# First-sequence ordering in the Mamba phase: chunk groups, time steps, block decays and state copy across TensorE, VectorE and GpSimd

A Trainium2 kernel in raw Bass, reviewed for correctness before it was run.

## The reference

~~~python
import numpy as np
import jax
import jax.numpy as jnp
def _softmax(x, axis=-1):
    return jax.nn.softmax(x, axis=axis)
def _gelu(x):
    return jax.nn.gelu(x, approximate=True)
def _silu(x):
    return jax.nn.silu(x)
def _sigmoid(x):
    return jax.nn.sigmoid(x)
def _layernorm(x, axis=-1, eps=1e-05):
    m = jnp.mean(x, axis=axis, keepdims=True)
    v = jnp.var(x, axis=axis, keepdims=True)
    return (x - m) / jnp.sqrt(v + eps)
def _scatter_add(tgt, idx, src, axis=0):
    return tgt.at[idx].add(src)
def _segment_sum(src, seg, n):
    return jax.ops.segment_sum(src, seg, n)
kernel_name = 'mk_macaron_d1_jaxref_r8_5b4eb3'
def setup_inputs(seed: int=0):
    np.random.seed(seed)
    _w = jnp.asarray
    def _L0_attn_setup():
        import jax, jax.numpy as jnp
        import numpy as np
        import math
        D_MODEL = 128
        EXPAND = 2
        D_INNER = EXPAND * D_MODEL
        HEADDIM = 16
        NHEADS = D_INNER // (HEADDIM * 2)
        D_STATE = 16
        NGROUPS = 1
        D_CONV = 4
        CHUNK = 32
        D_IN_PROJ = D_INNER + 2 * NGROUPS * D_STATE + NHEADS
        CONV_DIM = D_INNER // 2 + 2 * NGROUPS * D_STATE
        def _segsum(x):
            T = x.shape[-1]
            cs = jnp.cumsum(x, axis=-1)
            seg = cs[..., :, None] - cs[..., None, :]
            mask = jnp.tril(jnp.ones((T, T), dtype=bool))
            return jnp.where(mask, seg, -jnp.inf)
        def _ssd(X, Adt, B, C, chunk):
            b, l, h, p = X.shape
            c = l // chunk
            n = B.shape[-1]
            X = X.reshape(b, c, chunk, h, p)
            A = Adt.reshape(b, c, chunk, h).transpose(0, 3, 1, 2)
            B = B.reshape(b, c, chunk, n)
            C = C.reshape(b, c, chunk, n)
            A_cs = jnp.cumsum(A, axis=-1)
            Lmat = jnp.exp(_segsum(A))
            Y_diag = jnp.einsum('bcln,bcsn,bhcls,bcshp->bclhp', C, B, Lmat, X)
            decay_states = jnp.exp(A_cs[..., -1:] - A_cs)
            states = jnp.einsum('bcln,bhcl,bclhp->bchpn', B, decay_states, X)
            init = jnp.zeros_like(states[:, :1])
            states_cat = jnp.concatenate([init, states], axis=1)
            A_last = jnp.pad(A_cs[..., -1], ((0, 0), (0, 0), (1, 0)))
            decay_chunk = jnp.exp(_segsum(A_last))
            new_states = jnp.einsum('bhzc,bchpn->bzhpn', decay_chunk, states_cat)
            states_in = new_states[:, :-1]
            out_decay = jnp.exp(A_cs)
            Y_off = jnp.einsum('bcln,bchpn,bhcl->bclhp', C, states_in, out_decay)
            return (Y_diag + Y_off).reshape(b, l, h, p)
        def _forward(u, W_in, conv_w, conv_b, dt_bias, A_log, Dskip, ln_w, ln_b, W_out):
            b, l, _ = u.shape
            zxbcdt = jnp.einsum('bld,ed->ble', u, W_in)
            half = D_INNER // 2
            z = zxbcdt[..., :half]
            xBC = zxbcdt[..., half:half + CONV_DIM]
            dt = zxbcdt[..., half + CONV_DIM:]
            dt = jax.nn.softplus(dt + dt_bias)
            xBC_ncl = xBC.transpose(0, 2, 1)
            xBC_ncl = jax.lax.conv_general_dilated(xBC_ncl, conv_w, window_strides=(1,), padding=[(D_CONV - 1, 0)], feature_group_count=CONV_DIM, dimension_numbers=('NCH', 'OIH', 'NCH'))
            xBC = jax.nn.silu(xBC_ncl.transpose(0, 2, 1) + conv_b)
            x = xBC[..., :half]
            Bm = xBC[..., half:half + NGROUPS * D_STATE]
            Cm = xBC[..., half + NGROUPS * D_STATE:]
            A = -jnp.exp(A_log)
            xh = x.reshape(b, l, NHEADS, HEADDIM)
            y = _ssd(xh * dt[..., None], A * dt, Bm, Cm, CHUNK)
            y = y + xh * Dskip[None, None, :, None]
            y = y.reshape(b, l, half)
            y = jnp.concatenate([y, z], axis=-1)
            mu = jnp.mean(y, axis=-1, keepdims=True)
            var = jnp.mean((y - mu) ** 2, axis=-1, keepdims=True)
            y = (y - mu) / jnp.sqrt(var + 1e-05) * ln_w + ln_b
            return jnp.einsum('ble,de->bld', y, W_out)
        key = jax.random.key(seed)
        ks = jax.random.split(key, 10)
        u = jax.random.normal(ks[0], (2, 256, D_MODEL), dtype=jnp.float32)
        W_in = jax.random.normal(ks[1], (D_IN_PROJ, D_MODEL), dtype=jnp.float32) / math.sqrt(D_MODEL)
        conv_w = jax.random.normal(ks[2], (CONV_DIM, 1, D_CONV), dtype=jnp.float32) / math.sqrt(D_CONV)
        conv_b = jnp.zeros((CONV_DIM,), dtype=jnp.float32)
        dt = jnp.exp(jax.random.uniform(ks[3], (NHEADS,)) * (math.log(0.1) - math.log(0.001)) + math.log(0.001))
        dt = jnp.clip(dt, 0.0001, None)
        dt_bias = (dt + jnp.log(-jnp.expm1(-dt))).astype(jnp.float32)
        A_log = jnp.log(jax.random.uniform(ks[4], (NHEADS,), minval=1.0, maxval=16.0)).astype(jnp.float32)
        Dskip = jnp.ones((NHEADS,), dtype=jnp.float32)
        ln_w = jnp.ones((D_INNER,), dtype=jnp.float32)
        ln_b = jnp.zeros((D_INNER,), dtype=jnp.float32)
        W_out = jax.random.normal(ks[5], (D_MODEL, D_INNER), dtype=jnp.float32) / math.sqrt(D_INNER)
        return {'u': u, 'W_in': W_in, 'conv_w': conv_w, 'conv_b': conv_b, 'dt_bias': dt_bias, 'A_log': A_log, 'Dskip': Dskip, 'ln_w': ln_w, 'ln_b': ln_b, 'W_out': W_out}
    _L0_attn_in = _L0_attn_setup()
    def _L0_ffn_setup():
        import jax, jax.numpy as jnp
        import numpy as np
        BEST_K = 2
        def _expert(xf, w1, w3, w2):
            return jax.nn.silu(xf @ w1) * (xf @ w3) @ w2
        key = jax.random.key(seed)
        ks = jax.random.split(key, 9)
        E, S_sh, D, H = (8, 2, 128, 64)
        B, S = (2, 256)
        w = lambda k, shape: jax.random.normal(k, shape, dtype=jnp.float32) * 0.02
        return {'x': jax.random.normal(ks[0], (B, S, D), dtype=jnp.float32), 'router_w': w(ks[1], (D, E)), 'router_b': jnp.zeros((E,), dtype=jnp.float32), 'routed_w1': w(ks[2], (E, D, H)), 'routed_w3': w(ks[3], (E, D, H)), 'routed_w2': w(ks[4], (E, H, D)), 'shared_w1': w(ks[5], (S_sh, D, H)), 'shared_w3': w(ks[6], (S_sh, D, H)), 'shared_w2': w(ks[7], (S_sh, H, D))}
    _L0_ffn_in = _L0_ffn_setup()
    _d = {'L0_attn_u': _L0_attn_in['u'], 'L0_attn_W_in': _L0_attn_in['W_in'], 'L0_attn_conv_w': _L0_attn_in['conv_w'], 'L0_attn_conv_b': _L0_attn_in['conv_b'], 'L0_attn_dt_bias': _L0_attn_in['dt_bias'], 'L0_attn_A_log': _L0_attn_in['A_log'], 'L0_attn_Dskip': _L0_attn_in['Dskip'], 'L0_attn_ln_w': _L0_attn_in['ln_w'], 'L0_attn_ln_b': _L0_attn_in['ln_b'], 'L0_attn_W_out': _L0_attn_in['W_out'], 'L0_ffn_router_w': _L0_ffn_in['router_w'], 'L0_ffn_router_b': _L0_ffn_in['router_b'], 'L0_ffn_routed_w1': _L0_ffn_in['routed_w1'], 'L0_ffn_routed_w3': _L0_ffn_in['routed_w3'], 'L0_ffn_routed_w2': _L0_ffn_in['routed_w2'], 'L0_ffn_shared_w1': _L0_ffn_in['shared_w1'], 'L0_ffn_shared_w3': _L0_ffn_in['shared_w3'], 'L0_ffn_shared_w2': _L0_ffn_in['shared_w2']}
    _x0 = _d['L0_attn_u']
    _d['L0_attn_u'] = jax.random.normal(jax.random.fold_in(jax.random.key(seed), 1), (8, 512, 128), dtype=_x0.dtype)
    del _x0
    return _d
def reference(L0_attn_u, L0_attn_W_in, L0_attn_conv_w, L0_attn_conv_b, L0_attn_dt_bias, L0_attn_A_log, L0_attn_Dskip, L0_attn_ln_w, L0_attn_ln_b, L0_attn_W_out, L0_ffn_router_w, L0_ffn_router_b, L0_ffn_routed_w1, L0_ffn_routed_w3, L0_ffn_routed_w2, L0_ffn_shared_w1, L0_ffn_shared_w3, L0_ffn_shared_w2):
    def _L0_attn_ref(u, W_in, conv_w, conv_b, dt_bias, A_log, Dskip, ln_w, ln_b, W_out):
        import jax, jax.numpy as jnp
        import numpy as np
        import math
        D_MODEL = 128
        EXPAND = 2
        D_INNER = EXPAND * D_MODEL
        HEADDIM = 16
        NHEADS = D_INNER // (HEADDIM * 2)
        D_STATE = 16
        NGROUPS = 1
        D_CONV = 4
        CHUNK = 32
        D_IN_PROJ = D_INNER + 2 * NGROUPS * D_STATE + NHEADS
        CONV_DIM = D_INNER // 2 + 2 * NGROUPS * D_STATE
        def _segsum(x):
            T = x.shape[-1]
            cs = jnp.cumsum(x, axis=-1)
            seg = cs[..., :, None] - cs[..., None, :]
            mask = jnp.tril(jnp.ones((T, T), dtype=bool))
            return jnp.where(mask, seg, -jnp.inf)
        def _ssd(X, Adt, B, C, chunk):
            b, l, h, p = X.shape
            c = l // chunk
            n = B.shape[-1]
            X = X.reshape(b, c, chunk, h, p)
            A = Adt.reshape(b, c, chunk, h).transpose(0, 3, 1, 2)
            B = B.reshape(b, c, chunk, n)
            C = C.reshape(b, c, chunk, n)
            A_cs = jnp.cumsum(A, axis=-1)
            Lmat = jnp.exp(_segsum(A))
            Y_diag = jnp.einsum('bcln,bcsn,bhcls,bcshp->bclhp', C, B, Lmat, X)
            decay_states = jnp.exp(A_cs[..., -1:] - A_cs)
            states = jnp.einsum('bcln,bhcl,bclhp->bchpn', B, decay_states, X)
            init = jnp.zeros_like(states[:, :1])
            states_cat = jnp.concatenate([init, states], axis=1)
            A_last = jnp.pad(A_cs[..., -1], ((0, 0), (0, 0), (1, 0)))
            decay_chunk = jnp.exp(_segsum(A_last))
            new_states = jnp.einsum('bhzc,bchpn->bzhpn', decay_chunk, states_cat)
            states_in = new_states[:, :-1]
            out_decay = jnp.exp(A_cs)
            Y_off = jnp.einsum('bcln,bchpn,bhcl->bclhp', C, states_in, out_decay)
            return (Y_diag + Y_off).reshape(b, l, h, p)
        def _forward(u, W_in, conv_w, conv_b, dt_bias, A_log, Dskip, ln_w, ln_b, W_out):
            b, l, _ = u.shape
            zxbcdt = jnp.einsum('bld,ed->ble', u, W_in)
            half = D_INNER // 2
            z = zxbcdt[..., :half]
            xBC = zxbcdt[..., half:half + CONV_DIM]
            dt = zxbcdt[..., half + CONV_DIM:]
            dt = jax.nn.softplus(dt + dt_bias)
            xBC_ncl = xBC.transpose(0, 2, 1)
            xBC_ncl = jax.lax.conv_general_dilated(xBC_ncl, conv_w, window_strides=(1,), padding=[(D_CONV - 1, 0)], feature_group_count=CONV_DIM, dimension_numbers=('NCH', 'OIH', 'NCH'))
            xBC = jax.nn.silu(xBC_ncl.transpose(0, 2, 1) + conv_b)
            x = xBC[..., :half]
            Bm = xBC[..., half:half + NGROUPS * D_STATE]
            Cm = xBC[..., half + NGROUPS * D_STATE:]
            A = -jnp.exp(A_log)
            xh = x.reshape(b, l, NHEADS, HEADDIM)
            y = _ssd(xh * dt[..., None], A * dt, Bm, Cm, CHUNK)
            y = y + xh * Dskip[None, None, :, None]
            y = y.reshape(b, l, half)
            y = jnp.concatenate([y, z], axis=-1)
            mu = jnp.mean(y, axis=-1, keepdims=True)
            var = jnp.mean((y - mu) ** 2, axis=-1, keepdims=True)
            y = (y - mu) / jnp.sqrt(var + 1e-05) * ln_w + ln_b
            return jnp.einsum('ble,de->bld', y, W_out)
        return _forward(u, W_in, conv_w, conv_b, dt_bias, A_log, Dskip, ln_w, ln_b, W_out)
    def _L0_ffn_ref(x, router_w, router_b, routed_w1, routed_w3, routed_w2, shared_w1, shared_w3, shared_w2):
        import jax, jax.numpy as jnp
        import numpy as np
        BEST_K = 2
        def _expert(xf, w1, w3, w2):
            return jax.nn.silu(xf @ w1) * (xf @ w3) @ w2
        B, S, D = x.shape
        T = B * S
        xf = x.reshape(T, D)
        logits = xf @ router_w + router_b
        topk_vals, topk_idx = jax.lax.top_k(logits, BEST_K)
        sparse = jnp.full_like(logits, -jnp.inf)
        sparse = sparse.at[jnp.arange(T)[:, None], topk_idx].set(topk_vals)
        gates = jax.nn.softmax(sparse, axis=-1)
        routed = jax.vmap(_expert, in_axes=(None, 0, 0, 0))(xf, routed_w1, routed_w3, routed_w2)
        routed_out = jnp.einsum('etd,te->td', routed, gates)
        shared_out = jax.vmap(_expert, in_axes=(None, 0, 0, 0))(xf, shared_w1, shared_w3, shared_w2).sum(axis=0)
        return (routed_out + shared_out).reshape(B, S, D)
    x = L0_attn_u
    x = x + 0.5 * _L0_ffn_ref(_layernorm(x, axis=-1), L0_ffn_router_w, L0_ffn_router_b, L0_ffn_routed_w1, L0_ffn_routed_w3, L0_ffn_routed_w2, L0_ffn_shared_w1, L0_ffn_shared_w3, L0_ffn_shared_w2)
    x = x + _L0_attn_ref(_layernorm(x, axis=-1), L0_attn_W_in, L0_attn_conv_w, L0_attn_conv_b, L0_attn_dt_bias, L0_attn_A_log, L0_attn_Dskip, L0_attn_ln_w, L0_attn_ln_b, L0_attn_W_out)
    x = x + 0.5 * _L0_ffn_ref(_layernorm(x, axis=-1), L0_ffn_router_w, L0_ffn_router_b, L0_ffn_routed_w1, L0_ffn_routed_w3, L0_ffn_routed_w2, L0_ffn_shared_w1, L0_ffn_shared_w3, L0_ffn_shared_w2)
    return x
_drawn_inputs = setup_inputs
def setup_inputs(seed=0):
    import zlib
    import numpy as np
    out = dict(_drawn_inputs(seed))
    spreads = {'L0_attn_conv_b': (0.0, 0.1),
     'L0_attn_Dskip': (1.0, 0.2),
     'L0_attn_ln_w': (1.0, 0.2),
     'L0_attn_ln_b': (0.0, 0.1),
     'L0_ffn_router_b': (0.0, 0.8)}
    factors = {'L0_ffn_router_w': 8.0,
     'L0_ffn_routed_w1': 8.0,
     'L0_ffn_routed_w3': 8.0,
     'L0_ffn_routed_w2': 8.0,
     'L0_ffn_shared_w1': 8.0,
     'L0_ffn_shared_w3': 8.0,
     'L0_ffn_shared_w2': 8.0}
    for name, (base, spread) in spreads.items():
        noise = np.random.default_rng([zlib.crc32(name.encode()), seed]).standard_normal(out[name].shape)
        drawn = base * np.exp(spread * noise) if base else spread * noise
        out[name] = jnp.asarray(drawn.astype(out[name].dtype))
    for name, factor in factors.items():
        out[name] = (out[name] * factor).astype(out[name].dtype)
    return out
~~~

## The kernel before

This version passed the check below.

Parts that the change does not touch are left out, as marked.

~~~python
import concourse.bass as bass
from concourse import mybir
from contextlib import ExitStack
F32 = mybir.dt.float32
F32R = mybir.dt.float32r
BF16 = mybir.dt.bfloat16
ALU = mybir.AluOpType
ACT = mybir.ActivationFunctionType
AX = mybir.AxisListType
P = 128
B, L, D = 8, 512, 128
SEQ_TILES = L // P
TILES = B * SEQ_TILES
E, H, SHARED, TOP = 8, 64, 2, 2
PAIRS = (E + SHARED) // 2
EPS = 1e-5
HEADS, HDIM, STATE, TAPS = 8, 16, 16, 4
CHUNK = 32
BLOCKS = P // CHUNK
CHUNKS = L // CHUNK
HALF = HEADS * HDIM
HGROUPS = HEADS // BLOCKS
GATE_ROWS = TOP * 2 * E
ARTANH = [1.0 / (2 * k + 1) for k in range(8)]
class Own:
# ... lines 26 to 36 left out
    def close(self):
        assert self.n == self.most, self.n
def settle(engine, sem):
    engine.sem_inc(sem, 1)
def split_mm(pe, out, w_hi, w_lo, x_hi, x_lo, start, stop):
# ... lines 42 to 50 left out
class Norm:
    def __init__(self, nc, R, ctx, tag):
        def sb(name, shape):
            return [ctx.enter_context(nc.sbuf_tensor(f"{tag}_{name}{p}", shape, F32)) for p in range(2)]
        self.X, self.mhalf, self.settled = R["X"], R["mhalf"], R["settled"]
        self.stats_of = ctx.enter_context(nc.sbuf_tensor(f"{tag}_stats", [P, SEQ_TILES, 6], F32))
        self.mv, self.ve, self.rstd, self.xn = (sb("mv", [P, SEQ_TILES, 2]), sb("ve", [P, SEQ_TILES]),
                                                sb("rstd", [P, SEQ_TILES]), sb("xn", [P, SEQ_TILES, D]))
        self.own, self.ve_ready, self.rstd_ready, self.xn_ready = (
            ctx.enter_context(nc.semaphore(f"{tag}_{n}")) for n in ("norm_own", "ve_ready", "rstd_ready", "xn_ready"))
# ... lines 61 to 66 left out
    def moments(self, dve, s, p, tiles=range(SEQ_TILES)):
        for t in tiles:
            if t == 0:
                dve.wait_ge(self.own, s * 2 + 1)
                settle(dve, self.settled)
            i = dve.bn_aggr(self.mv[p][:, t, :], self.stats_of[:, t, :])
            if t == SEQ_TILES - 1:
# ... lines 74 to 100 left out
class Gates:
    OPS = 18
# ... lines 103 to 138 left out
    def place(self):
        self.own.ready()
        N = SEQ_TILES * TOP
# ... lines 142 to 146 left out
class Routing:
    def __init__(self, nc, R, ctx, tag, norm):
        def sb(name, shape, dt=F32):
            return ctx.enter_context(nc.sbuf_tensor(f"{tag}_{name}", shape, dt))
# ... lines 151 to 162 left out
        (self.xT_ready, self.xh_ready, self.xl_ready, self.logits_ready, self.dm_ready, self.ed_ready, self.spots_ready,
         self.gate_own) = (ctx.enter_context(nc.semaphore(f"{tag}_{n}")) for n in (
# ... lines 165 to 187 left out
def ffn_phase(nc, tag, R, norm, routing, next_norm, loading, weights, signals, out_dram):
    X, ident = R["X"], R["ident"]
    with ExitStack() as ctx:
        def sb(name, shape, dt=F32):
            return ctx.enter_context(nc.sbuf_tensor(f"{tag}_{name}", shape, dt))
        def sem(name):
            return R["all_phases"].enter_context(nc.semaphore(f"{tag}_{name}"))
# ... lines 195 to 201 left out
        PT, PS, PB, PD = R["bank"][0:4]
        PG = [R["bank"][4], R["bank"][6]]
        PU = [R["bank"][5], R["bank"][7]]
# ... lines 205 to 211 left out
        ROUTED = PAIRS - 1
        CREDIT = {prod_ready: 2, hl_ready: PAIRS, down_done: PAIRS, oT_ready: 1, back_ready: 1, x_done: 1}
# ... lines 214 to 235 left out
        def _(pool):
# ... lines 237 to 250 left out
            if loading:
                loading.pool_down(pool)
            def step(s, p, first, last):
                if not first:
                    low_part(s - 1, 4)
                low_part(s, 0)
# ... lines 257 to 270 left out
        def _(act):
# ... lines 272 to 292 left out
            if loading:
                routing.x_high(act, 0, 0, PT)
                loading.scalar_weights(act)
            def step(s, p, first, last):
                silu(s, p, 0)
                if not last:
                    routing.x_high(act, s + 1, 1 - p, PT)
                if not first:
                    high_part(s - 1, 4)
                gates_out(s, p)
# ... lines 303 to 305 left out
                high_part(s, 1)
                if not first:
                    out_copy(s - 1)
                silu(s, p, 3)
# ... lines 310 to 316 left out
        def _(dve):
# ... lines 318 to 374 left out
            else:
# ... lines 376 to 379 left out
                g.place()
            def step(s, p, first, last):
                if last:
                    ahead = next_norm is not None
# ... lines 384 to 429 left out
                g.largest(1)
                if not first:
                    residual(s - 1)
                g.equal(1)
# ... lines 434 to 443 left out
                g.place()
                if first and weights:
                    weights.taps(dve)
            run_steps(dve, step)
            residual(B - 1)
        @block.tensor
        def _(pe):
# ... lines 451 to 483 left out
            if loading:
# ... lines 485 to 489 left out
                pe.wait_ge(loading.up_split, 2)
            def step(s, p, first, last):
                up(s, p, 0)
                if not last:
                    pe.wait_ge(x_done, s - 1 + CREDIT[x_done]) if not first else None
                    routing.x_turn(pe, s + 1, 1 - p, PT)
                if not first:
                    down(s - 1, 2)
                gates_turn(s, p)
                up(s, p, 1)
                if first and loading:
                    pe.wait_ge(loading.gates_spreader, 1)
                    pe.wait_ge(loading.down_split, 1)
                gates_spread(s, p, 1)
                if not first:
                    down(s - 1, 3)
                up(s, p, 2)
                if not last:
                    routing.router(pe, s + 1, 1 - p, PS)
                if not first:
                    down(s - 1, 4)
                gates_spread(s, p, 2)
                up(s, p, 3)
                if not first:
                    back(s - 1)
                down(s, 0)
# ... lines 516 to 523 left out
CONSTANTS = {}
CORE = ("ident", "mhalf", "euler", "order")
CORE_COLUMNS = P + 2 * SEQ_TILES + E
def constants():
    import numpy as np
    row = np.arange(P)
    made = {"ident": np.eye(P),
            "mhalf": np.full((P, SEQ_TILES), -0.5),
            "euler": np.full((P, SEQ_TILES), np.exp(1.0)),
            "order": np.tile(E - np.arange(E), (P, 1)),
# ... lines 534 to 554 left out
def allocate(nc, R, ins, ctx):
    def sb(name, shape, dt=F32):
        return ctx.enter_context(nc.sbuf_tensor(name, shape, dt))
    NU = PAIRS * P
    R["settled"] = ctx.enter_context(nc.semaphore("settled"))
# ... lines 560 to 568 left out
    R["bank"] = [ctx.enter_context(nc.psum_tensor(f"bank{k}", [P, 512], F32)) for k in range(8)]
class Loading:
    def __init__(self, nc, R, ins, ctx):
        NU = PAIRS * P
        self.R, self.ins = R, ins
        self.wg, self.wu, self.wd, self.wd_half = (
            ctx.enter_context(nc.sbuf_tensor(f"{n}_in", [P, NU], F32)) for n in ("wg", "wu", "wd", "wd_half"))
        (self.core_in, self.const_in, self.router_in, self.wg_in, self.wu_in, self.wd_in, self.hi_ready, self.halved,
         self.router_split, self.up_split, self.down_split, self.gates_spreader) = (
            ctx.enter_context(nc.semaphore(n)) for n in (
                "core_in", "const_in", "router_in", "wg_in", "wu_in", "wd_in", "hi_ready", "halved", "router_split",
                "up_split", "down_split", "gates_spreader"))
        self.x_loaded = [ctx.enter_context(nc.semaphore(f"x_loaded{s}")) for s in range(3)]
# ... lines 582 to 605 left out
    def scalar_weights(self, act):
        R = self.R
# ... lines 608 to 630 left out
class MambaWeights:
    def __init__(self, nc, R, ins, ctx):
        def sb(name, shape, dt=F32):
            R[name] = ctx.enter_context(nc.sbuf_tensor(name, shape, dt))
            return R[name]
        def tmp(name, shape, dt=F32):
            return ctx.enter_context(nc.sbuf_tensor(name, shape, dt))
        def sems(names):
            return [ctx.enter_context(nc.semaphore(n)) for n in names.split()]
        self.R, self.ins = R, ins
        W = TAPS * P
# ... lines 642 to 708 left out
    def vector_skip(self, dve):
        R = self.R
# ... lines 711 to 787 left out
class MambaSignals:
    def __init__(self, nc, ctx):
        def sems(names):
            return [ctx.enter_context(nc.semaphore(f"m_{n}")) for n in names.split()]
        self.tensor = sems("xT_ready dt_ready cum_ready total_ready z_ready x_ready bc_ready xt_ready bt_ready g_ready "
                           "g_spread seg0_ready seg1_ready y_ready st_ready stt_ready yoff_ready yt_ready o_ready")
        self.scalar = sems("xh_ready exp_ready decay_ready carry_ready xc_ready cb_ready e0_ready e1_ready "
                           "states_copied xb_act yT_ready")
        self.vector = sems("xl_ready neg_ready at_ready ab_ready totx_ready xdt_ready xdec_ready xb_dve bm_ready "
                           "gm_ready m0_ready m1_ready scan_done yo_ready yz_ready ve2_ready zstats_done x_done")
        self.gpsimd = sems("r0_ready r1_ready cm_ready rstd2_ready bias_added state_ready")
    @staticmethod
    def start(engine, made):
        for one in made:
            engine.sem_inc(one, 1)
def mamba_phase(nc, R, signals, norm, next_norm, next_routing, weights):
    X, bk = R["X"], R["bank"]
    with ExitStack() as ctx:
        def sb(name, shape, dt=F32):
            return ctx.enter_context(nc.sbuf_tensor(f"m_{name}", shape, dt))
        def sems(names):
            return [R["all_phases"].enter_context(nc.semaphore(f"m_{n}")) for n in names.split()]
        TH = SEQ_TILES * HEADS
        NC = BLOCKS * STATE
        PAD = TAPS - 1
# ... lines 813 to 818 left out
        ecd = [sb(f"ecd{p}", [P, 2 * TH]) for p in range(2)]
        amask, aB = sb("amask", [P, P]), sb("aB", [P, CHUNKS * HGROUPS])
        totX = sb("totX", [TH, CHUNKS])
        carry = sb("carry", [P, STATE, CHUNKS])
        xc, Cc, Bc = sb("xc", [P, L]), sb("Cc", [NC, L]), sb("Bc", [STATE, L])
        xdt, xdec = sb("xdt", [P, L]), sb("xdec", [P, L])
        XB = sb("XB", [P, SEQ_TILES, BLOCKS, HGROUPS, BLOCKS * HDIM])
        Bm, Gm = sb("Bm", [P, SEQ_TILES, BLOCKS, STATE]), sb("Gm", [P, SEQ_TILES, P])
        a_parts = [sb(f"a_{k}", [P, CHUNKS * HGROUPS], F32R) for k in ("hi", "lo")]
        Rg = [[sb(f"Rg{g}{k}", [P, CHUNKS, CHUNK], F32R) for k in ("hi", "lo")] for g in range(HGROUPS)]
        Eg = [sb(f"Eg{g}", [P, L]) for g in range(HGROUPS)]
        Mg = [sb(f"Mg{g}", [P, BLOCKS, SEQ_TILES, CHUNK]) for g in range(HGROUPS)]
        after_chunk, state = sb("after_chunk", [P, STATE, CHUNKS]), sb("state", [P, CHUNKS, STATE])
        STs, Cm = sb("STs", [NC, L]), sb("Cm", [NC, L])
        yo, y = sb("yo", [P, L]), sb("y", [P, L])
# ... lines 834 to 836 left out
        PZ = [bk[0], bk[2]]
        PS = bk[1]
        PXT, PX, PBT, PST = bk[3], bk[3], bk[3], bk[3]
        PSTT, PYO, PBC, PGR = bk[4], bk[4], bk[4], bk[4]
        PY = bk[5]
        PSEG = [bk[6], bk[7]]
        PYT = bk[7]
        PXCT, PG = bk[6], bk[6]
        NEXT_XT, NEXT_LOGITS = bk[6], bk[1]
        SUM0, BT0 = 2 * TH, STATE * CHUNKS
        (xT_ready, dt_ready, cum_ready, total_ready, z_ready, x_ready, bc_ready, xt_ready, bt_ready, g_ready, g_spread,
         seg0_ready, seg1_ready, y_ready, st_ready, stt_ready, yoff_ready, yt_ready, o_ready) = signals.tensor
        (xh_ready, exp_ready, decay_ready, carry_ready, xc_ready, cb_ready, e0_ready, e1_ready, states_copied,
         xb_act, yT_ready) = signals.scalar
        (xl_ready, neg_ready, at_ready, ab_ready, totx_ready, xdt_ready, xdec_ready, xb_dve, bm_ready, gm_ready,
         m0_ready, m1_ready, scan_done, yo_ready, yz_ready, ve2_ready, zstats_done, x_done) = signals.vector
        r0_ready, r1_ready, cm_ready, rstd2_ready, bias_added, state_ready = signals.gpsimd
        own_time, own_out, own_decay, own_parts, pads_cleared, xb_cleared = sems(
            "own_time own_out own_decay own_parts pads_cleared xb_cleared")
        TIME_OPS, OUT_OPS = 15, 2
        def now(engine, *which):
            s, which = which[-1], which[:-1]
            for one in which:
                engine.wait_ge(one, s + 2)
        def before(engine, *which):
            s, which = which[-1], which[:-1]
            for one in which:
# ... lines 864 to 867 left out
            return slice(t * P, (t + 1) * P)
        def spread_block(engine, c, b):
            src = xdt[c * CHUNK:(c + 1) * CHUNK, :].rearrange("p (t g b k) -> p t g b k", t=SEQ_TILES, g=HGROUPS,
                                                              b=BLOCKS)[:, :, :, b, :]
            return XB[b * CHUNK:(b + 1) * CHUNK, :, c, :, b * HDIM:(b + 1) * HDIM], src
        block = ctx.enter_context(nc.Block())
        @block.gpsimd
        def _(pool):
            for p in range(2):
                pool.memset(xh[p][:, 0:PAD].bitcast(F32), 0.0)
                pool.memset(xl[p][:, 0:PAD].bitcast(F32), 0.0)
            pool.memset(carry[:, :, 0:1], 0.0)
            pool.memset(state[:, 0:1, :], 0.0).then_inc(pads_cleared, 1)
            pool.memset(XB[:, :, :, :, :], 0.0).then_inc(xb_cleared, 1)
            def out_power(s):
                now(pool, ve2_ready, s)
                pool.tensor_tensor(rstd2[:, :], ve2[:, :], R["mhalf"], ALU.pow).then_inc(rstd2_ready, 1)
            def spread_decays(s):
                now(pool, ab_ready, s)
                settle(pool, R["settled"])
                pool.tensor_copy(a_parts[0][:, :], aB[:, :]).then_inc(own_parts, 1)
                pool.wait_ge(own_parts, s * 2 + 1)
                pool.tensor_tensor(a_parts[1][:, :], aB[:, :], a_parts[0][:, :], ALU.subtract).then_inc(own_parts, 1)
                for g, (seg, done) in enumerate(((seg0_ready, r0_ready), (seg1_ready, r1_ready))):
                    before(pool, seg, s)
                    for k in range(2):
                        if k and not g:
                            pool.wait_ge(own_parts, s * 2 + 2)
                        a = a_parts[k][:, :].rearrange("p (c g o) -> p c g o", g=HGROUPS, o=1)[:, :, g, :]
                        i = pool.tensor_tensor(Rg[g][k][:, :, :], a.to_broadcast([P, CHUNKS, CHUNK]),
                                               R["causal"].rearrange("p (o l) -> p o l", o=1)
                                               .to_broadcast([P, CHUNKS, CHUNK]), ALU.mult)
                    i.then_inc(done, 1)
            def add_bias(s):
                pool.wait_ge(xn_ready, s + 1)
                seq = X[:, bass.ds(s * SEQ_TILES, SEQ_TILES), :]
                pool.tensor_tensor(seq, seq, R["out_bias"][:, :].rearrange("p (o d) -> p o d", o=1)
                                   .to_broadcast([P, SEQ_TILES, D]), ALU.add).then_inc(bias_added, 1)
            def step(s, p, first, last):
                add_bias(s)
                if not first:
                    out_power(s - 1)
                if not last:
                    norm.power(pool, s + 2, p)
                else:
                    next_norm.power(pool, 0, 0)
                    next_norm.power(pool, 1, 1)
                now(pool, cb_ready, s)
                before(pool, yoff_ready, s)
                pool.tensor_tensor(tiles(Cm, P), tiles(Cc, P),
                                   R["own_chunk"][0:NC, :].rearrange("p (o l) -> p o l", o=1)
                                   .to_broadcast([NC, SEQ_TILES, P]), ALU.mult).then_inc(cm_ready, 1)
                if not last:
                    spread_decays(s + 1)
                states(s)
            def states(s):
                now(pool, scan_done, s)
                before(pool, stt_ready, s)
                settle(pool, R["settled"])
                pool.tensor_copy(state[:, 1:, :],
                                 after_chunk[:, :, 0:CHUNKS - 1].rearrange("p n c -> p c n")).then_inc(state_ready, 1)
            spread_decays(0)
            run_steps(pool, step)
            out_power(B - 1)
            next_routing.softmax_power(pool, 0)
        @block.scalar
        def _(act):
            def x_high(s, p):
                now(act, xT_ready, s)
                act.activation(xh[p][:, PAD:], PXT[:, :], ACT.Copy).then_inc(xh_ready, 1)
            def dt_exp(s):
                now(act, neg_ready, s)
                act.activation(u[:, :], neg[:, :], ACT.Exp).then_inc(exp_ready, 1)
            def decays(s, p):
                now(act, total_ready, s)
                act.activation(ecd[p][:, :], PS[:, SUM0:SUM0 + 2 * TH], ACT.Exp).then_inc(decay_ready, 1)
            def carries(s):
                before(act, scan_done, s)
                act.activation(carry[:, :, 1:], PS[:, 257:256 + CHUNKS].rearrange("p (o c) -> p o c", o=1)
                               .to_broadcast([P, STATE, CHUNKS - 1]), ACT.Exp).then_inc(carry_ready, 1)
            def states_copy(s):
                now(act, stt_ready, s)
                before(act, yoff_ready, s)
                act.activation(STs[:, :], PSTT[0:NC, :], ACT.Copy).then_inc(states_copied, 1)
            def y_copy(s):
                now(act, yt_ready, s)
                before(act, o_ready, s)
                act.activation(yT[:, :], PYT[:, :], ACT.Copy).then_inc(yT_ready, 1)
            def x_out(s):
                now(act, x_ready, s)
                before(act, y_ready, s)
                act.activation(xc[:, :], PX[:, :], ACT.Silu, bias=R["cb_x"][:, 0:1]).then_inc(xc_ready, 1)
            def bc_out(s):
                now(act, bc_ready, s)
                before(act, cm_ready, s)
                act.activation(Cc[:, :], PBC[0:NC, :], ACT.Silu, bias=R["cb_bc"][0:NC, 0:1])
                act.activation(Bc[:, :], PBC[NC:NC + STATE, :], ACT.Silu, bias=R["cb_bc"][NC:NC + STATE, 0:1])\
                    .then_inc(cb_ready, 1)
            x_high(0, 0)
# ... lines 967 to 974 left out
            def exps(s):
                for g, (seg, m, done) in enumerate(((seg0_ready, m0_ready, e0_ready), (seg1_ready, m1_ready, e1_ready))):
                    now(act, seg, s)
                    before(act, m, s)
                    act.activation(Eg[g][:, :], PSEG[g][:, :], ACT.Exp).then_inc(done, 1)
            def spread_x(s):
# ... lines 981 to 985 left out
                i.then_inc(xb_act, 1)
            def step(s, p, first, last):
                if first:
                    decays(0, 0)
                    carries(0)
# ... lines 991 to 1012 left out
        def _(dve):
# ... lines 1014 to 1020 left out
            class TimeSteps:
# ... lines 1022 to 1055 left out
                def decay(self):
                    dve.tensor_tensor(self.th(at), self.th(dt[self.p]), self.row(R["decay_rate"]), ALU.mult)\
                        .then_inc(at_ready, 1)
            def block_decays(s):
                now(dve, cum_ready, s)
                dve.tensor_tensor(amask[:, :].rearrange("p (c b) -> p c b", b=BLOCKS),
                                  PS[:, 128:256].rearrange("p (c b) -> p c b", b=BLOCKS),
                                  R["own_block"].rearrange("p (o b) -> p o b", o=1)
                                  .to_broadcast([P, CHUNKS * HGROUPS, BLOCKS]), ALU.mult).then_inc(own_decay, 1)
                dve.tensor_tensor(totX[:, :].rearrange("p (t c) -> p t c", c=BLOCKS),
                                  PS[0:TH, 272:272 + BLOCKS].rearrange("p (o c) -> p o c", o=1)
# ... lines 1067 to 1069 left out
                dve.wait_ge(own_decay, s + 1)
                before(dve, r1_ready, s)
                dve.tensor_reduce(aB[:, :], amask[:, :].rearrange("p (c b) -> p c b", b=BLOCKS), AX.X, ALU.add)\
                    .then_inc(ab_ready, 1)
# ... lines 1074 to 1076 left out
            def y_sum(s):
                now(dve, y_ready, yo_ready, s)
                before(dve, yt_ready, s)
                dve.tensor_tensor(y[:, :], yo[:, :], PY[:, :], ALU.add).then_inc(yz_ready, 1)
            def y_stats(s, t):
                if t == 0:
                    now(dve, yz_ready, s)
                    settle(dve, R["settled"])
                i = dve.bn_stats(stats2[:, t, 0, :], y[:, tile(t)])
                if t == SEQ_TILES - 1:
                    i.then_inc(own_out, 1)
            def y_moments(s, t):
                if t == 0:
                    now(dve, zstats_done, s)
                    dve.wait_ge(own_out, s * OUT_OPS + 1)
                    settle(dve, R["settled"])
                i = dve.bn_aggr(mv2[:, t, :], stats2[:, t, :, :].rearrange("p k n -> p (k n)"))
                if t == SEQ_TILES - 1:
# ... lines 1095 to 1137 left out
            g.own.close()
            block_decays(0)
            weights.vector_z(dve)
            def xdt_product(s, p):
                now(dve, xt_ready, s)
                before(dve, xb_act, s)
                dve.tensor_tensor(per_head(xdt), per_head(PXCT), heads(dt[p], 0), ALU.mult).then_inc(xdt_ready, 1)
            def xdec_product(s, p):
                now(dve, xdt_ready, s)
                now(dve, decay_ready, s)
                before(dve, st_ready, s)
                dve.tensor_tensor(per_head(xdec), per_head(xdt), heads(ecd[p], TH), ALU.mult).then_inc(xdec_ready, 1)
            def b_of_chunks(s):
                now(dve, bt_ready, s)
                dve.tensor_tensor(Bm[:, :, :, :],
# ... lines 1153 to 1155 left out
                                  .to_broadcast([P, SEQ_TILES, BLOCKS, STATE]), ALU.mult).then_inc(bm_ready, 1)
            def g_masked(s):
                now(dve, g_ready, s)
                before(dve, g_spread, s)
                dve.tensor_tensor(Gm[:, :, :], tiles(PG, P),
                                  R["causal_block"].rearrange("p (o l) -> p o l", o=1).to_broadcast([P, SEQ_TILES, P]),
                                  ALU.mult).then_inc(gm_ready, 1)
            def spread_x(s):
                before(dve, y_ready, s)
                for c in range(BLOCKS // 2):
                    for b in range(BLOCKS):
# ... lines 1167 to 1172 left out
            def scan(s):
                now(dve, st_ready, s)
                now(dve, carry_ready, s)
                before(dve, state_ready, s)
                dve.tensor_tensor_scan(after_chunk[:, :, :].rearrange("p n c -> p (n c)"),
                                       carry[:, :, :].rearrange("p n c -> p (n c)"), PST[:, 0:STATE * CHUNKS],
                                       0.0, ALU.mult, ALU.add).then_inc(scan_done, 1)
            def step(s, p, first, last):
                copies = [(c, b) for c in range(BLOCKS // 2) for b in range(BLOCKS)]
                back = not first
                ahead = not last
                def apart(i, work, *args):
                    g.own.mark(i)
                    if first and work not in (norm.moments, norm.variance):
                        spread_one(0, *copies.pop(0)) if copies else None
                    elif work in (y_stats, y_moments, y_variance):
                        work(s - 1, *args)
                    elif work:
                        work(dve, s + 2, p, *args)
                    g.own.ready()
                def time_lines():
                    apart(g.plus_two(), norm.moments, [0])
                    apart(g.inverse(), norm.moments, [1])
                    apart(g.ratio(), y_moments, 0)
                    apart(g.square(), y_moments, 1)
                    apart(g.term(7), y_moments, 2)
                    apart(g.term(6), y_moments, 3)
                    apart(g.term(5), norm.moments, [2])
                    apart(g.term(4), y_variance)
                    apart(g.term(3), norm.moments, [3])
                    apart(g.term(2), None)
                    apart(g.term(1), norm.variance)
                    apart(g.term(0), None)
                    apart(g.softplus(), None)
                    g.decay()
                    g.own.close()
                def finish():
                    now(dve, g_spread, s)
                    decayed(s, 0, e0_ready, m0_ready)
                    scan(s)
                    decayed(s, 1, e1_ready, m1_ready)
                    z_stats(s)
                    if ahead:
                        norm.apply(dve, s + 2, p)
                    else:
                        next_norm.first_apply(dve)
                if first:
                    x_low(1, 1)
                    norm.stats(dve, 2)
                    xdt_product(0, 0)
                    g = TimeSteps(1, 1)
                    g.own.link(g.biased())
                    g.own.link(g.raw())
                    g.negative()
                    g.positive()
                    b_of_chunks(0)
                    g_masked(0)
                    xdec_product(0, 0)
                    dve.wait_ge(xb_cleared, 1)
                    time_lines()
                    block_decays(1)
                    finish()
                    return
                if ahead:
                    x_low(s + 1, 1 - p)
                    norm.stats(dve, s + 2)
                if back:
                    states_part(s - 1, 1 - p)
                    y_sum(s - 1)
                if ahead:
                    g = TimeSteps(s + 1, 1 - p)
                    apart(g.biased(), y_stats, 0)
                    apart(g.raw(), y_stats, 1)
                    g.negative()
                    g.positive()
                    if back:
                        y_stats(s - 1, 2)
                        y_stats(s - 1, 3)
                    time_lines()
                else:
                    for t in range(SEQ_TILES):
                        y_stats(s - 1, t)
                    next_norm.stats(dve, 0)
                    for t in range(SEQ_TILES):
                        y_moments(s - 1, t)
                    next_norm.moments(dve, 0, 0)
                    y_variance(s - 1)
                    next_norm.variance(dve, 0, 0)
                    next_norm.stats(dve, 1)
                    next_norm.moments(dve, 1, 1)
                    next_norm.variance(dve, 1, 1)
                if back:
                    residual(s - 1)
                xdt_product(s, p)
                if ahead:
                    block_decays(s + 1)
                xdec_product(s, p)
                b_of_chunks(s)
                g_masked(s)
                spread_x(s)
                finish()
# ... lines 1274 to 1304 left out
        def _(pe):
# ... lines 1306 to 1309 left out
            def x_turn(s, p):
                pe.wait_ge(xn_ready, s + 1)
                if not isinstance(s, int) or s > 1:
                    before(pe, scan_done, s - 1)
                elif s == 1:
                    now(pe, xc_ready, 0)
                four(lambda t: PXT[:, tile(t)], lambda t: xn[p][:, t, :], R["ident"], xT_ready)
            def times(s, p):
                now(pe, xl_ready, s)
                before(pe, carry_ready, s)
                before(pe, ab_ready, s)
                for t in range(SEQ_TILES):
                    out, tt = PS[:, t * 2 * HEADS:(t + 1) * 2 * HEADS], slice(PAD + t * P, PAD + (t + 1) * P)
# ... lines 1323 to 1333 left out
            def totals(s):
                now(pe, totx_ready, s)
                pe.matmul(PS[:, 256:256 + CHUNKS], R["own_head"][0:TH, :], totX[:, :], start=True, stop=True)\
                    .then_inc(total_ready, 1)
            def conv(out, w, p, done, taps=range(TAPS)):
# ... lines 1339 to 1348 left out
            def segments(s):
                now(pe, r0_ready, s)
                before(pe, gm_ready, s)
                segment(s, 0, seg0_ready)
                now(pe, r1_ready, s)
                if not isinstance(s, int) or s > 0:
                    before(pe, yT_ready, s - 1)
                segment(s, 1, seg1_ready)
            def states_turn(s):
                now(pe, state_ready, s)
                now(pe, m1_ready, s)
                settle(pe, R["settled"])
                four(lambda t: PSTT[0:NC, tile(t)],
                     lambda t: state[:, t * BLOCKS:(t + 1) * BLOCKS, :].rearrange("p c n -> p (c n)"),
                     R["ident"], stt_ready)
            def states_out(s):
                now(pe, states_copied, s)
# ... lines 1366 to 1379 left out
            def z_and_output(s, p):
                before(pe, x_done, s)
                for t in range(SEQ_TILES):
                    tt = slice(PAD + t * P, PAD + (t + 1) * P)
# ... lines 1384 to 1401 left out
            def xc_turn(s):
                now(pe, xc_ready, s)
                four(lambda t: PXCT[:, tile(t)], lambda t: xc[:, tile(t)], R["ident"], xt_ready)
            def groups(s):
                now(pe, cb_ready, s)
                settle(pe, R["settled"])
                four(lambda t: PBT[:, BT0 + t * STATE:BT0 + (t + 1) * STATE], lambda t: Bc[:, tile(t)],
                     R["ident"][0:STATE, 0:STATE], bt_ready)
                now(pe, xdt_ready, s)
                for t in range(SEQ_TILES):
                    i = pe.matmul(PG[:, tile(t)], Bc[:, tile(t)], Cc[0:STATE, tile(t)], start=True, stop=True)
                i.then_inc(g_ready, 1)
            def chunk_parts(s):
                now(pe, gm_ready, s)
                for c in range(BLOCKS):
                    i = pe.matmul(PGR[:, tile(c)], R["spread"], Gm[:, :, c * CHUNK:(c + 1) * CHUNK], start=True, stop=True)
                i.then_inc(g_spread, 1)
                now(pe, xdec_ready, s)
                now(pe, bm_ready, s)
                for t in range(SEQ_TILES):
                    out = PST[:, 0:STATE * CHUNKS].rearrange("p (n c) -> p c n", c=CHUNKS)[:, t * BLOCKS:(t + 1) * BLOCKS, :]
                    i = pe.matmul(out, xdec[:, tile(t)], Bm[:, t, :, :], start=True, stop=True)
                i.then_inc(st_ready, 1)
                before(pe, yz_ready, s)
                for t in range(SEQ_TILES):
                    pe.matmul(PY[:, tile(t)], xc[:, tile(t)], R["skip"][:, :], start=(t == 0), stop=False,
                              skip_group_check=True)
            def own_part(s):
                now(pe, xb_dve, s)
                now(pe, xb_act, s)
                for g, m in ((0, m0_ready), (1, m1_ready)):
                    now(pe, m, s)
                    for t in range(SEQ_TILES):
                        for c in range(BLOCKS):
                            at_col = t * P + g * BLOCKS * HDIM
                            i = pe.matmul(PY[c * CHUNK:(c + 1) * CHUNK, at_col:at_col + BLOCKS * HDIM],
                                          Mg[g][:, c, t, :], XB[:, t, c, g, :], start=False, stop=True,
                                          skip_group_check=True)
                i.then_inc(y_ready, 1)
            def step(s, p, first, last):
                if first:
                    pe.wait_ge(weights.centred, 1)
                    pe.wait_ge(weights.weights_ready, 1)
                    xc_turn(0)
                    z_and_output(0, 0)
                    times(1, 1)
                    groups(0)
                    now(pe, gm_ready, 0)
                    segments(0)
                    chunk_parts(0)
                    sums(1)
                    totals(1)
                    own_part(0)
                    return
                states_turn(s - 1)
                if not last:
                    x_turn(s + 1, 1 - p)
                segments(s)
                states_out(s - 1)
                if not last:
                    times(s + 1, 1 - p)
                conv(PX[:, :], "wx", p, x_ready)
                now(pe, e1_ready, s)
                y_turn(s - 1)
                before(pe, yo_ready, s)
                conv(PBC[:, :], "wbc", p, bc_ready, range(TAPS - 1))
                output(s - 1)
                conv(PBC[:, :], "wbc", p, bc_ready, [TAPS - 1])
                now(pe, e0_ready, s)
                xc_turn(s)
                if not last:
                    sums(s + 1)
                groups(s)
                z_and_output(s, p)
                if not last:
                    totals(s + 1)
                chunk_parts(s)
                own_part(s)
            run_steps(pe, step)
            states_turn(B - 1)
            now(pe, gm_ready, B - 1)
            next_routing.x_turn(pe, 0, 0, NEXT_XT)
            states_out(B - 1)
            next_routing.router(pe, 0, 0, NEXT_LOGITS)
            y_turn(B - 1)
            output(B - 1)
def program(nc, ins, out):
    with ExitStack() as ctx:
        R = {"all_phases": ctx}
# ... lines 1491 to 1498 left out
def kernel(**inputs):
# ... lines 1500 to 1505 left out
    ins = {name: nc.dram_tensor(name, a.shape, mybir.dt.from_np(a.dtype), kind="ExternalInput").ap()
           for name, a in arrays.items()}
    out = nc.dram_tensor("out", (B, L, D), F32, kind="ExternalOutput").ap()
# ... lines 1509 to 1511 left out
~~~

## The change

The first trip of the Mamba phase has no earlier sequence to overlap with, so the change shortens its critical path. TensorE runs `groups(0)` ahead of `times(1, 1)`, and VectorE takes `b_of_chunks(0)` and `g_masked(0)` before the time-step chain of sequence 1, so the segment and chunk matmuls of sequence 0 can start sooner. `block_decays(1)` moves behind the scan and the second `decayed` call. On GpSimd `states(0)` goes ahead of `spread_decays(1)` to match. Later trips keep their order.

~~~diff
--- before.py
+++ after.py
@@ -902,8 +902,14 @@
                 pool.wait_ge(xn_ready, s + 1)
                 seq = X[:, bass.ds(s * SEQ_TILES, SEQ_TILES), :]
                 pool.tensor_tensor(seq, seq, R["out_bias"][:, :].rearrange("p (o d) -> p o d", o=1)
                                    .to_broadcast([P, SEQ_TILES, D]), ALU.add).then_inc(bias_added, 1)
+            def states(s):
+                now(pool, scan_done, s)
+                before(pool, stt_ready, s)
+                settle(pool, R["settled"])
+                pool.tensor_copy(state[:, 1:, :],
+                                 after_chunk[:, :, 0:CHUNKS - 1].rearrange("p n c -> p c n")).then_inc(state_ready, 1)
             def step(s, p, first, last):
                 add_bias(s)
                 if not first:
                     out_power(s - 1)
@@ -916,17 +922,14 @@
                 before(pool, yoff_ready, s)
                 pool.tensor_tensor(tiles(Cm, P), tiles(Cc, P),
                                    R["own_chunk"][0:NC, :].rearrange("p (o l) -> p o l", o=1)
                                    .to_broadcast([NC, SEQ_TILES, P]), ALU.mult).then_inc(cm_ready, 1)
+                if first:
+                    states(s)
                 if not last:
                     spread_decays(s + 1)
-                states(s)
-            def states(s):
-                now(pool, scan_done, s)
-                before(pool, stt_ready, s)
-                settle(pool, R["settled"])
-                pool.tensor_copy(state[:, 1:, :],
-                                 after_chunk[:, :, 0:CHUNKS - 1].rearrange("p n c -> p c n")).then_inc(state_ready, 1)
+                if not first:
+                    states(s)
             spread_decays(0)
             run_steps(pool, step)
             out_power(B - 1)
             next_routing.softmax_power(pool, 0)
@@ -1210,8 +1213,10 @@
                     now(dve, g_spread, s)
                     decayed(s, 0, e0_ready, m0_ready)
                     scan(s)
                     decayed(s, 1, e1_ready, m1_ready)
+                    if first:
+                        block_decays(1)
                     z_stats(s)
                     if ahead:
                         norm.apply(dve, s + 2, p)
                     else:
@@ -1219,19 +1224,18 @@
                 if first:
                     x_low(1, 1)
                     norm.stats(dve, 2)
                     xdt_product(0, 0)
+                    b_of_chunks(0)
+                    g_masked(0)
                     g = TimeSteps(1, 1)
                     g.own.link(g.biased())
                     g.own.link(g.raw())
                     g.negative()
                     g.positive()
-                    b_of_chunks(0)
-                    g_masked(0)
                     xdec_product(0, 0)
                     dve.wait_ge(xb_cleared, 1)
                     time_lines()
-                    block_decays(1)
                     finish()
                     return
                 if ahead:
                     x_low(s + 1, 1 - p)
@@ -1443,10 +1447,10 @@
                     pe.wait_ge(weights.centred, 1)
                     pe.wait_ge(weights.weights_ready, 1)
                     xc_turn(0)
                     z_and_output(0, 0)
+                    groups(0)
                     times(1, 1)
-                    groups(0)
                     now(pe, gm_ready, 0)
                     segments(0)
                     chunk_parts(0)
                     sums(1)
~~~

## The check

The check is the build for the chip, then a run in the instruction-level simulator with its race detector on. The run must end, and the outputs must be finite and agree with the reference within bounds. The ways it can end:

A. it passes
B. a data race: two accesses to the same memory (SBUF, PSUM or DRAM) that nothing orders, a PSUM bank conflict among them
C. a semaphore race: a wait that different increments can meet, or an increment or clear that is not ordered with a wait and can change what the wait sees
D. deadlock or hang: instructions wait on each other for ever, whether the build finds the cycle, the simulator stops, or the run times out
E. NaN or inf turns up in an output or on the way
F. wrong values: finite, but they differ from the reference by more than the check allows
G. a read of memory that was never written or still holds another tile's data, or an access out of bounds
H. the build refuses the kernel: no space, an operand or instruction that the hardware rules do not allow, or a check of the builder such as low-precision accumulation
I. the chip stops the program with an error

## The review, before the run

The waits resolve as follows: `now(engine, sem, s)` waits for s + 2, and `before` concerns the previous trip. Every signal starts at 1.

**Least trusted: PSUM bank 3 on TensorE's first trip.** `PXT, PX, PBT, PST = bk[3], bk[3], bk[3], bk[3]`, so one bank serves four uses.
- `times(1, 1)` needs `xl_ready` of sequence 1, and the first trip holds no `x_turn`. So `x_turn(1, 1)` ran before the loop. Its special case `elif s == 1: now(pe, xc_ready, 0)` fits that.
- Bank 3 then holds the transposed sequence 1 in all 512 columns. ScalarE reads it in `x_high(1, 1)`. VectorE reads it in `x_low(1, 1)`, the first call of its own first trip; that body is not shown, but the high/low split implies the read.
- `groups(0)` writes `PBT[:, BT0 + t * STATE:...]` with `BT0 = 16 * 16 = 256`. That is columns 256 to 319 on all 128 partitions, inside `PXT`.

In the old order `times(1, 1)` came first, and its `now(pe, xl_ready, s)` (value 3) held TensorE until `x_low(1, 1)` had read the bank. In the new order TensorE's visible waits before the B transposes are these:
- `weights.centred` and `weights.weights_ready`, which appear to be weight preparation. `weights.vector_z` precedes `x_low(1, 1)` on VectorE.
- `xc_ready` for sequence 0, from ScalarE.
- `before(pe, x_done, 0)`, already met by the initial increment.
- `cb_ready` for sequence 0, from ScalarE's `bc_out(0)`.

None of them follows `x_low(1, 1)`. `now(pe, xdt_ready, s)` would imply it, because `xdt_product(0, 0)` follows `x_low` on VectorE. But it stands inside `groups` after the four B transposes, so it protects only the `PG` matmuls. `settle` is only an increment.

The write to bank 3 is therefore unordered with VectorE's read of the same bytes. The Trainium skill's page on PSUM says that two engines on one bank and quadrant at once is a collision the hardware does not arbitrate. Later trips are safe, since `times(s + 1, 1 - p)` precedes `conv(PX...)` and `groups(s)`.

**Deadlock.**
- `groups(0)` needs `cb_ready` and `xdt_ready`; `xdt_product` is ahead of `b_of_chunks` and `g_masked` on VectorE. No cycle.
- `g.biased()` presumably needs `dt_ready` of sequence 1. TensorE issues `times(1, 1)` right after `groups(0)`, without needing the time steps.
- `block_decays(1)` now follows `decayed(0, 1)`, which needs `e1_ready`. `segments(0)` and `chunk_parts(0)` precede `sums(1)` and `totals(1)` on TensorE, so it resolves. ScalarE must run `exps(0)` before waiting for `total_ready` of sequence 1. That order is hidden, but `carries(1)` already needed `scan(0)`.
- `own_part(0)` waits behind `totals(1)`, but `m0_ready` and `m1_ready` do not need it.
- GpSimd's `states(0)` needs `scan_done` of sequence 0, which does not need `spread_decays(1)`. The swap agrees with VectorE's new order.

**Counts.** Each moved function still runs once per sequence, so `own_parts` (`s * 2 + 1`), `own_decay` (`s + 1`), `ab_ready` and `state_ready` keep their values.

**Other buffers.**
- Bank 6: `PXCT` is read by `xdt_product` before the G matmuls, through `xdt_ready`. Segment 0 waits for `gm_ready`.
- Bank 1: `times(1, 1)` still waits for `carry_ready` and `ab_ready` of sequence 0.
- `aB` is guarded by `before(dve, r1_ready, s)`.
- `Rg` is guarded by `before(pool, seg, s)`.
- Bank 3 from `PBT` to `PST` is guarded by `bm_ready`.

Shapes, dtypes and arithmetic are unchanged. If simulated timing happens to finish `x_low` first, the values stay right, but the ordering is still missing.

A 0.13, B 0.78, C 0.02, D 0.04, E 0.005, F 0.015, G 0.005, H 0.003, I 0.002

Forecast: B

## The result

The version failed with a data race.

~~~text
PsumBankConflict: PSUM bank conflict (core 0): PE WRITE(bank3) and the earlier DVE READ(bank3) both use PSUM bank 3, partitions 0-31, and nothing orders them: the earlier instruction is DVE instruction #442 and engine PE is only synchronized with DVE instructions through #441. Two engines may not access one 2048-byte PSUM bank within the same 32-partition quadrant at the same time, reads included and whether or not their bytes overlap (here partitions 0-127 on DVE and 0-127 on PE): the bank is one single-ported RAM per partition and the hardware does not arbitrate. On trn2 the NEFF runs to completion and NRT reports TRAINIUM_NC_ERROR_TYPE_PSUM_COLLISION (NRT_EXEC_COMPLETED_WITH_ERR, code 1004), a colliding read can return corrupted data and a colliding Activation or DVE write is mostly dropped; measured for every pairing of a PE write, an Activation read or write and a DVE read or write in one block, clean across quadrants and across banks. Order the two with a semaphore wait, or put them on different banks. (neuron-cc's scheduler fences such pairs, in a pass concourse does not run; Tile serializes the accesses to each PSUM bank.)
Prior Instruction I-2044 : DVE TensorTensor wait:S[m_xh_ready]>=3 out=[dt.float32r@m_xl1_set+3:[[515, 128], [1, 512]]] in=[dt.float32@bank3_set:[[512, 128], [1, 512]], dt.float32r@m_xh1_set+3:[[515, 128], [1, 512]]] op=AluOpType.subtract  update:S[m_xl_ready]++1
Current Instruction I-2877 :  PE Matmult out=[dt.float32@bank3_set+256:[[512, 128], [1, 16]]] in=[dt.float32@const_set:[[1996, 16], [1, 16]], dt.float32@m_Bc_set:[[512, 16], [1, 128]]] start_tensor_calc=True stop_tensor_calc=True is_transpose=True tile_size=(32, 128) tile_position=(0, 0) 
~~~

## The repair

A later version passed the same check. Against the failing version:

~~~diff
--- before.py
+++ after.py
@@ -1442,18 +1442,19 @@
                                           Mg[g][:, c, t, :], XB[:, t, c, g, :], start=False, stop=True,
                                           skip_group_check=True)
                 i.then_inc(y_ready, 1)
             def step(s, p, first, last):
                 if first:
                     pe.wait_ge(weights.centred, 1)
                     pe.wait_ge(weights.weights_ready, 1)
                     xc_turn(0)
                     z_and_output(0, 0)
+                    now(pe, xl_ready, 1)
                     groups(0)
                     times(1, 1)
                     now(pe, gm_ready, 0)
                     segments(0)
                     chunk_parts(0)
                     sums(1)
                     totals(1)
                     own_part(0)
                     return
~~~

## Why

The fault is an unordered use of PSUM bank 3 on the first trip. The line `PXT, PX, PBT, PST = bk[3], bk[3], bk[3], bk[3]` gives one bank to four uses.

Before TensorE enters its first trip, bank 3 holds the transposed sequence 1. The first trip has no `x_turn`, yet its `times(1, 1)` waits for `xl_ready` of sequence 1. VectorE reads the bank in `x_low(1, 1)`, the first call of its own first trip.

The tool's earlier instruction is that read. It is a DVE subtract of all 512 columns of `bank3_set` with `m_xh1_set`, it writes `m_xl1_set`, it waits for `m_xh_ready` of at least 3 (s + 2 with s = 1), and it increments `m_xl_ready`.

The later instruction is the first B transpose of `groups(0)`. Its output is `bank3_set+256` with 16 columns, which is `PBT[:, BT0 + t * STATE:...]` at t = 0, since `BT0 = STATE * CHUNKS` is 16 * 16 = 256. Its input is `m_Bc_set`.

In the version that passed, `times(1, 1)` stood ahead of `groups(0)`. Its `now(pe, xl_ready, s)` with s = 1 waits for 3, a value reached only when `x_low(1, 1)` has finished reading. That wait served `times`, but through program order it also released bank 3 for `groups(0)`. The change put `groups(0)` first and left the wait behind.

The waits ahead of the transposes do not replace it. `cb_ready` comes from ScalarE. `now(pe, xdt_ready, s)` would follow `x_low` on VectorE, but it stands after the four transposes and covers only the `PG` matmuls. `settle(pe, R["settled"])` only increments. The message says the same in numbers: PE is synchronised with DVE through #441, and the read is #442.

The repair is the single line `now(pe, xl_ready, 1)` before `groups(0)`. It waits for `xl_ready` to reach 3 before `groups(0)` writes the bank. It also covers ScalarE's read in `x_high(1, 1)`, because `x_low` itself waited for `xh_ready` of at least 3. The line therefore puts back a real order and does not merely silence the check. It caused no deadlock in the run that passed, and the same wait stood at this place in the earlier passing version, as the first line of `times(1, 1)`. The wait inside `times(1, 1)` is then already met.

The repaired version keeps everything else in the change: the new place of `block_decays(1)`, the earlier `b_of_chunks(0)` and `g_masked(0)`, and `states(0)` ahead of `spread_decays(1)` on GpSimd. As it passed the same check, these moves have nothing to do with the fault.

The evidence does not settle which wait carried PE as far as #441. Nor does it say whether the two accesses overlapped in simulated time, since the checker reports missing order. Whether the reordering saves time is not shown.

## On a chip

Yes, if the accesses meet in time or come in the wrong order. The tool message and the Trainium skill's page on PSUM both say that the hardware does not arbitrate between a TensorE write and a VectorE read in one bank and quadrant: when the two collide, the run ends with status 1004, and the read can return wrong data. By the code the bytes overlap too, at columns 256 to 319, so a transpose that landed before the subtract would also spoil the low part of sequence 1; no chip run is shown.

## The review in hindsight

The review was right in letter and cause. The deciding step was to follow the four names of bank 3 to one buffer and then list every visible wait that TensorE passes before the B transposes: "None of them follows `x_low(1, 1)`." It also saw that `now(pe, xdt_ready, s)` would have helped but stands too late inside `groups`.

It inferred from the high/low split that `x_low` reads `PXT`, and marked that body as not shown. The message confirms the inference with `bank3_set` as an input of the subtract. The column arithmetic, starting at 256, also matches the reported output. No real flaw appears in the parts the run tested.

## What to carry to other kernels

When two calls on one engine are swapped, list the waits inside the call that moves later and ask which later instructions relied on them through program order. Do this first for PSUM banks that several names share, since a wait written for one operand may also be what frees a bank for another use. A wait does not protect an access that its engine issues before it, so check that it stands before the first write and not in the middle of the function. For two engines with no order between them, sharing a bank and quadrant is enough for a conflict, even where the bytes differ.
